# A change to a kernel

A Trainium2 kernel in raw Bass. Each change is traced through the code before it is run; then its result is given, and at the end why.

## The inputs

From the reference program:

~~~python
kernel_name = 'mk_xattn_ffn_d4_seqx_r8_c213b9'
~~~

The reference program's inputs, by name, type and shape:

~~~text
x: float32 [32, 64, 128]
ctx_1024: float32 [32, 64, 128]
_lenS2: int32 [32]
mask_BxS2_bk0: bool [32, 64]
L0_xattn_igate_w: float32 [4, 384]
L0_xattn_igate_b: float32 [4]
L0_xattn_fgate_w: float32 [4, 384]
L0_xattn_fgate_b: float32 [4]
L0_xattn_out_w: float32 [128]
L0_ffn_router_w: float32 [8, 128]
L0_ffn_w1: float32 [8, 256, 128]
L0_ffn_b1: float32 [8, 256]
L0_ffn_w2: float32 [8, 128, 256]
L0_ffn_b2: float32 [8, 128]
L1_xattn_Wq: float32 [128, 1024]
L1_xattn_Wk: float32 [128, 1024]
L1_xattn_Wv: float32 [128, 1024]
L1_xattn_Wo: float32 [1024, 128]
L1_xattn_q_norm_w: float32 [64]
L1_xattn_k_norm_w: float32 [64]
L1_ffn_gate_w: float32 [8, 128]
L1_ffn_up_w: float32 [8, 128, 128]
L1_ffn_up_b: float32 [8, 128]
L1_ffn_down_w: float32 [8, 128, 128]
L1_ffn_down_b: float32 [8, 128]
L1_ffn_sh_up_w: float32 [128, 128]
L1_ffn_sh_up_b: float32 [128]
L1_ffn_sh_down_w: float32 [128, 128]
L1_ffn_sh_down_b: float32 [128]
L2_xattn_sa_wq: float32 [128, 1024]
L2_xattn_sa_wk: float32 [128, 1024]
L2_xattn_sa_wv: float32 [128, 1024]
L2_xattn_sa_wo: float32 [1024, 128]
L2_xattn_sa_bo: float32 [128]
L2_xattn_ca_wq: float32 [128, 1024]
L2_xattn_ca_wk: float32 [128, 1024]
L2_xattn_ca_wv: float32 [128, 1024]
L2_xattn_ca_wo: float32 [1024, 128]
L2_xattn_ca_bo: float32 [128]
L2_xattn_ln1_g: float32 [128]
L2_xattn_ln1_b: float32 [128]
L2_xattn_ln2_g: float32 [128]
L2_xattn_ln2_b: float32 [128]
L2_xattn_ln3_g: float32 [128]
L2_xattn_ln3_b: float32 [128]
L2_xattn_fc1_w: float32 [128, 512]
L2_xattn_fc1_b: float32 [512]
L2_xattn_fc2_w: float32 [512, 128]
L2_xattn_fc2_b: float32 [128]
L2_ffn_ternary_weight: int32 [128, 128]
L2_ffn_bias: float32 [128]
L2_ffn_act_scale: float32 []
L3_xattn_Wq: float32 [128, 128]
L3_xattn_bq: float32 [128]
L3_xattn_Wk: float32 [128, 128]
L3_xattn_bk: float32 [128]
L3_xattn_Wv: float32 [128, 128]
L3_xattn_bv: float32 [128]
L3_xattn_Wo: float32 [128, 128]
L3_xattn_bo: float32 [128]
L3_ffn_W_in: float32 [128, 512]
L3_ffn_b_in: float32 [512]
L3_ffn_W_out: float32 [512, 128]
L3_ffn_b_out: float32 [128]
~~~

## The kernel

This version passes the check below. Parts that the changes do not touch are left out, as marked.

~~~python
from contextlib import ExitStack
import concourse.bass as bass
from concourse import mybir
F32 = mybir.dt.float32
I32 = mybir.dt.int32
U32 = mybir.dt.uint32
U8 = mybir.dt.uint8
ALU = mybir.AluOpType
ACT = mybir.ActivationFunctionType
AX = mybir.AxisListType.X
ABSMAX = bass.bass_isa.ReduceOp.absmax
P = 128
B, S, D = 32, 64, 128
T = B * S
TILES = T // P
PAIRS = TILES // 2
PT = 2 * P
# ... lines 18 to 34 left out
WIDTH = sum(n for _, n in SECTIONS)
ROWS = ["out_w", "sa_bo", "ca_bo", "ln1_g", "ln1_b", "ln2_g", "ln2_b", "ln3_g", "ln3_b", "fc2_b",
        "tern_b", "l3_bo", "l3_bout"]
class Stage:
    def __init__(self, index, units, before, sems, reps=PAIRS, ring=6, shift=0, banks=None):
        self.index, self.units, self.reps, self.shift, self.banks = index, units, reps, shift, banks
        self.names = [n for n, _ in units]
# ... lines 42 to 44 left out
        self.per = {e: sum(1 for _, k in units if k == e) for e in "av"}
        self.ring = ring
    def bank(self, name):
        if self.banks:
            return self.banks[name]
        return (self.names.index(name) + self.shift) % self.ring
# ... lines 51 to 55 left out
    def _emptied(self, p, j, back):
        e = self.units[j][1]
        order = sum(1 for _, k in self.units[:j + 1] if k == e)
# ... lines 59 to 73 left out
def build_program(nc, wpack, x_in, ctxT_in, rows_in, moeb_in, lens_in, mask_in, tern_in, scale_in, out,
                  layers=8):
    es = ExitStack()
    with es:
# ... lines 78 to 89 left out
        x_all = sb("x_all", [P, TILES, D])
        xT_all = sb("xT_all", [P, T])
        ctxT_all = sb("ctxT_all", [P, T])
        tok_all = sb("tok_all", [P, TILES, D])
        neg_len = sb("neg_len", [P, T])
        neg_mask = sb("neg_mask", [P, T])
        rows = sb("rows", [P, len(ROWS), D])
        moeb = sb("moeb", [9, 2, D])
        ternw = sb("ternw", [P, D])
        ident = sb("ident", [P, P])
        xs = sb("xs", [P, PT])
        cs = sb("cs", [P, PT])
        xn = sb("xn", [P, 2, D])
        xr = sb("xr", [P, 2, D])
        st = sb("st", [P, 2, 6])
        mv = sb("mv", [P, 2, 2])
        var = sb("var", [P, 2])
        rstd = sb("rstd", [P, 2])
# ... lines 108 to 130 left out
        eps = sb("eps", [P, 1])
        big = es.enter_context(nc.psum_tensor("banks", [P, 8, 512], F32))
        def bank(i):
            return big[:, i, :]
        ybank = bank(6)[:, 0:PT].rearrange("p (u d) -> p u d", u=2)
# ... lines 136 to 138 left out
        tern_i = work[:, 11008:11008 + D].bitcast(I32)
        def row(name, n=2):
            i = ROWS.index(name)
            return rows[:, i:i + 1, :].to_broadcast([P, n, D])
        def pair(ap3, p):
            return ap3[:, bass.ds(2 * p, 2), :]
# ... lines 145 to 158 left out
        xn_ready = sem("xn_ready")
# ... lines 160 to 163 left out
        var_ready = sem("var_ready")
# ... lines 165 to 249 left out
            def at(self, p, k):
                return self.sem, p * self.n + k
        main = (st[:], mv[:], var[:], rstd[:])
        inner = (small[:, 0:12].rearrange("p (u n) -> p u n", u=2), small[:, 12:16].rearrange("p (u n) -> p u n", u=2),
# ... lines 254 to 260 stand in the diff
            v.drain()
# ... lines 262 to 274 stand in the diff
        for s in [first] + run:
            per = {ffn2: 2, lstm: 1}.get(s, 1)
            if s in (hid3, out3):
                per = 0
            roots[s] = (count, per)
            count += 4 if s is first else per * PAIRS
        def root(s, p, k):
            return p * roots[s][1] + (roots[s][0] + k)
        def take_root(g, s, p, k):
            take_root_of(g, root(s, p, k), main)
        def take_root_of(g, value, held):
            g.wait_ge(var_ready, value)
            _, _, var, rstd = held
            g.tensor_tensor(rstd, var, nhalf[:, 0:2], ALU.pow).then_inc(rstd_ready, 1)
        def store_normed(v, s, p):
            pass
        def turn_normed(pe, g, read=None):
            pe.wait_ge(xn_ready, g)
            pe.wait_ge(xt_stored, g)
            for u in range(2):
                ins = pe.transpose(xtbank[:, u * P:(u + 1) * P], xn[:, u, :], ident[:])
                if read and u == 0:
                    ins.then_inc(read, 1)
            ins.then_inc(xt_filled, 1)
# ... lines 299 to 304 left out
        def g_of(s, p):
            return p + PAIRS * stages_run.index(s)
# ... lines 307 to 339 left out
        normed = (xn, xr)
# ... lines 341 to 363 left out
        def first_vector(v):
            def stats(c):
                v.wait_ge(x_in_done[c // 2], 16)
                for t in range(4 * c, 4 * c + 4):
                    v.bn_stats(st16[:, t, :], x_all[:, t, :])
# ... lines 369 to 372 left out
                v.tensor_scalar(var16[:, 4 * c:4 * c + 4], mv16[:, 4 * c:4 * c + 4, 1], 1e-5, None, ALU.add) \
                    .then_inc(var_ready, 1)
            def apply(p):
# ... lines 376 to 378 left out
                for u in range(2):
                    t = 2 * p + u
                    ins = v.tensor_scalar(normed[p % 2][:, u, :], x_all[:, t, :], mv16[:, t, 0:1], rstd16[:, t:t + 1],
                                          ALU.subtract, ALU.mult)
                ins.then_inc(xn_ready, 1)
# ... lines 384 to 387 left out
            v.tensor_tensor(fold, ident[0:64, 0:32], ident[0:64, 32:64], ALU.add)
# ... lines 389 to 404 left out
            v.scalar_tensor_tensor(out=lstm_center.rearrange("p (h e) -> p h e", h=4),
                                   in0=quarter[:, :, None].to_broadcast([P, 4, 32]), scalar=-1.0 / 32,
                                   in1=ident[:].rearrange("p (h e) -> p h e", h=4), op0=ALU.mult, op1=ALU.add) \
                .then_inc(center_made, 1)
            v.wait_ge(rest_in, 96)
            v.tensor_scalar(lstm_ow.rearrange("p (u d) -> p u d", u=2), row("out_w"), 1.0, None, ALU.add) \
# ... lines 411 to 418 left out
            v.tensor_tensor(neg_len[:].rearrange("p (b k) -> p b k", k=S),
                            iseq[:, None, :].to_broadcast([P, B, S]),
                            lensf[:, :, None].to_broadcast([P, B, S]), ALU.is_ge)
# ... lines 422 to 431 left out
        def first_tensor(pe):
            gw = w("gates").rearrange("p (k g d h) -> p k g d h", k=3, g=2, d=2)
            def gates(p):
                pe.wait_ge(xt_stored, p + 2)
                for u in range(2):
                    f, t = (2 * p + u) // 8, (2 * p + u) % 8
                    for k in range(2):
                        bk = gates_banks[f][:, 0:P].rearrange("p (g d t h) -> p g d t h", g=2, d=2, t=8)
                        ins = pe.matmul(bk[:, :, :, t, :],
                                        (ctxT_all if k else xT_all)[:, PT * p + P * u:PT * p + P * u + P],
# ... lines 442 to 444 left out
            def gates_turned(f):
                pe.wait_ge(gates_taken, f + 1)
                for k in range(2):
                    ins = pe.transpose(rows_bank[:, PT * k + P * f:PT * k + P * f + P],
                                       lstm_t[:, P * f + 64 * k:P * f + 64 * k + 64], ident[:])
                ins.then_inc(rows_filled, 1)
            pe.wait_ge(ident_made, 1)
            for p in range(PAIRS):
                pe.wait_ge(xn_ready, p + 1)
                if p >= 2:
                    pe.wait_ge(xt_stored, p)
                for u in range(2):
                    ins = pe.transpose(turn_banks[p % 2][:, u * P:(u + 1) * P], normed[p % 2][:, u, :], ident[:])
# ... lines 458 to 467 left out
        def lstm_tensor(pe):
            s = lstm
            def values(p):
                if p:
                    pe.wait_ge(*v_taken.at(p - 1, 1))
                for u in range(2):
                    c = PT * p + P * u
                    ins = pe.matmul(v_bank[:, u * P:(u + 1) * P], ctxT_all[:, c:c + P], lstm_center, start=True,
                                    stop=True)
                ins.then_inc(v_filled.sem, 1)
            def products(p):
# ... lines 479 to 481 left out
                for u in range(2):
                    for b in range(2):
                        c = (2 * u + b) * S
                        for g, name in enumerate("ab"):
                            bk = bank(s.bank(f"q{name}{p}"))
                            ins = pe.matmul(bk[b * S:(b + 1) * S, u * P:(u + 1) * P],
                                            ctxT_all[g * S:(g + 1) * S, PT * p + c:PT * p + c + S],
# ... lines 489 to 523 left out
            for f in range(2):
                ins = pe.transpose(em_bank[:, 32 * f:32 * f + 32], lstm_m[0:32, P * f:P * f + P], ident[0:32, 0:32])
            ins.then_inc(em_filled, 1)
            for p in range(PAIRS):
# ... lines 528 to 534 left out
                if p >= 2:
                    turn_normed(pe, g_of(s, p) - 1)
        def lstm_tensor_late(pe):
            turn_normed(pe, g_of(lstm, PAIRS - 1))
        def lstm_scalar(act):
# ... lines 540 to 549 left out
            act.activation(lstm_z, rows_bank[:, PT:2 * PT], ACT.Identity, bias=w("gate_bias")[0:64, 1:2])
            act.activation(lstm_ig, rows_bank[:, 0:PT], ACT.Identity, bias=w("gate_bias")[0:64, 0:1]) \
# ... lines 552 to 556 left out
            act.activation(lstm_e, lstm_e, ACT.Ln, bias=1.0).then_inc(ln_made, 1)
# ... lines 558 to 576 left out
        def lstm_vector(v, opening):
# ... lines 578 to 604 left out
            def scale(p):
# ... lines 606 to 608 left out
                v.tensor_tensor(lstm_n[p % 2].rearrange("p (g e) -> p g e", e=32),
                                bank(s.bank(f"n{p}"))[:, 0:264].rearrange("p (g e) -> p g e", e=33)[:, :, 0:32],
                                lstm_hq[:, :, None].to_broadcast([P, 8, 32]), ALU.mult).then_inc(dve_emptied, 1)
                v.drain().then_inc(scaled.sem, 1)
            def residual(p):
                v.wait_ge(*weighted.at(p, 1))
                v.tensor_tensor(pair(x_all, p), lstm_w[p % 2], pair(x_all, p), ALU.add)
                v.drain()
                norm_stats(v, pair(x_all, p))
            def ending(p):
                v.wait_ge(xt_filled, g_of(s, p) + BUMP)
                norm_apply(v, pair(x_all, p), xn, root(s, p, 1)).then_inc(xn_ready, 1)
# ... lines 621 to 624 left out
            v.scalar_tensor_tensor(out=lstm_lf, in0=lstm_z, scalar=0.0, in1=lstm_e, op0=ALU.min, op1=ALU.subtract)
# ... lines 626 to 629 left out
            v.tensor_tensor(lstm_g, lstm_ig, lstm_cs, ALU.subtract).then_inc(g_made, 1)
# ... lines 631 to 633 left out
            for f in range(2):
                v.tensor_tensor(lstm_rhs[32:64, f, :, :, :],
                                lstm_G[32:64, P * f:P * f + P].rearrange("p (b q) -> p b q", b=2)[:, :, None, :]
                                .to_broadcast([32, 2, 4, S]),
                                neg_hsel[32:64, None, :, None].to_broadcast([32, 2, 4, S]), ALU.mult) \
# ... lines 639 to 658 left out
        def lstm_pool(g):
            s = lstm
            def queries(p):
# ... lines 662 to 664 left out
                g.tensor_tensor(lstm_q[p % 2], cols(xT_all, p)[:, None, :].to_broadcast([P, 2, PT]),
                                qmask[:, :, None].to_broadcast([P, 2, PT]), ALU.mult)
                g.drain().then_inc(staged, 1)
            def spread(p):
                g.wait_ge(g_made, 1)
                f, t = p // 4, 2 * (p % 4)
                g.tensor_tensor(lstm_lhs[0:32, 2 * p:2 * p + 2, :],
                                lstm_g[0:32, None, P * f:P * f + P].to_broadcast([32, 2, P]),
                                tsel[0:32, t:t + 2, None].to_broadcast([32, 2, P]), ALU.mult)
                g.drain().then_inc(lhs_made.sem, 1)
            def selectors(f, lo, hi):
                g.tensor_copy(lstm_lhs[64:128, 8 * f + lo:8 * f + hi, :].rearrange("p t (b k) -> p (t b) k", b=2),
                              ident[64:128, None, 64:128].to_broadcast([64, 2 * (hi - lo), S]))
                g.drain()
                g.tensor_copy(lstm_lhs[32:64, 8 * f + lo:8 * f + hi, :],
                              tsel[32:64, lo:hi, None].to_broadcast([32, hi - lo, P]))
                g.drain()
            g.wait_ge(selectors_made, 1)
            g.tensor_copy(lstm_rhs[64:128].rearrange("p f b h q -> p (f b h) q"),
                          causal[64:128, None, :].to_broadcast([64, 16, S]))
            g.drain()
            g.tensor_copy(lstm_rhs[0:32].rearrange("p f b h q -> p (f b) h q"),
                          hsel[0:32, None, :, None].to_broadcast([32, 4, 4, S]))
# ... lines 688 to 721 left out
        def moe(s):
# ... lines 723 to 726 left out
            dnw = w("m0_down").rearrange("p (c f) -> p c f", f=D)
            def tensor(pe):
# ... lines 729 to 735 left out
                def part(ring, i, p):
                    g = g_of(s, p)
                    pe.wait_ge(staged, g + 1 - PAIRS)
                    for name in ring.names:
# ... lines 740 to 750 left out
                        elif name == "combT":
                            for u in range(2):
                                ins = pe.transpose(bk[0:8, u * P:(u + 1) * P], comb[:, u, 0:8], ident[:])
# ... lines 754 to 758 left out
                        else:
# ... lines 760 to 762 left out
                            for u in range(2):
                                for e in range(2):
                                    for c in range(2):
                                        k = 2 * (2 * j + e) + c
                                        ins = pe.matmul(bk[:, (2 * u + e) * D:(2 * u + e + 1) * D],
# ... lines 768 to 774 left out
                        if name == "down2":
                            turn_normed(pe, g)
                        if name == "down3":
                            pe.wait_ge(*ring.emptied(i, "combT"))
                            for u in range(2):
                                ins = pe.matmul(ybank[:, u, :], combT[0:8, u * P:(u + 1) * P], moeb[0:8, 0, :],
# ... lines 781 to 788 left out
            def scalar(act):
                def part(ring, i, p):
                    for name in ring.names:
# ... lines 792 to 801 left out
                        for c in range(2):
                            ins = act.activation(hT[:, 2 * j + c, :], bank(ring.bank(name))[:, c * PT:(c + 1) * PT],
                                                 ACT.Gelu, bias=w("m0_upb")[:, 2 * j + c:2 * j + c + 1])
# ... lines 805 to 853 left out
            def ending(v, p):
                v.wait_ge(xt_filled, g_of(s, p) + BUMP)
                norm_apply(v, pair(x_all, p), xn, root(s, p, 1)).then_inc(xn_ready, 1)
# ... lines 857 to 893 left out
        def moe_shared(s):
# ... lines 895 to 1014 left out
            def vector_steps(v):
# ... lines 1016 to 1055 left out
                def sum_up(p):
                    v.wait_ge(y_filled, p + yb(s))
                    v.tensor_tensor(pair(x_all, p), ybank, pair(x_all, p), ALU.add).then_inc(y_taken.sem, 1)
                    v.drain()
                    norm_stats(v, pair(x_all, p))
                def ending(p):
# ... lines 1062 to 1064 left out
                    v.tensor_tensor(pair(tok_all, p), xn[:], row("sa_bo"), ALU.add).then_inc(xn_ready, 1)
# ... lines 1066 to 1088 left out
                def main():
# ... lines 1090 to 1115 left out
        def soft_in(v, s, i, p, u, neg, h):
# ... lines 1117 to 1135 left out
            for half in range(2):
                v.tensor_tensor(every[:, 8 * half:8 * half + 8, :],
                                bank(s.bank(f"s{u}{half}")).rearrange("p (g k) -> p g k", k=S),
                                mxs[:, u, 8 * half:8 * half + 8, None].to_broadcast([P, 8, S]), ALU.subtract) \
# ... lines 1140 to 1144 left out
        def soft_out(v, p, u, h):
# ... lines 1146 to 1151 left out
            v.tensor_tensor(every, every, rs[:, u, :, None].to_broadcast([P, 16, S]), ALU.mult) \
                .then_inc(h["prob"].sem, 1)
        def probs_turned(pe, s, i, p, u, ready):
            pe.wait_ge(*ready.at(p, u + 1))
            for half in range(2):
                name = f"p{u}{half}"
                pe.wait_ge(*s.bank_free(i, name))
                for c in range(4):
                    ins = pe.transpose(bank(s.bank(name))[:, c * P:(c + 1) * P],
                                       sm[:, u, 512 * half + c * P:512 * half + (c + 1) * P], ident[:])
# ... lines 1162 to 1167 left out
        def attention(tag, s, wq, wk, wv, wo, group, neg, end):
            h = {k: Handoff(f"{tag}_{k}", 2) for k in ("arg", "exp", "prob")}
# ... lines 1170 to 1174 left out
            wo = w(wo).rearrange("p (c f) -> p c f", f=D)
# ... lines 1176 to 1216 left out
            def make_gains(v):
                v.wait_ge(weights_in[group], 16)
                v.memset(head_sum, 0.0)
                for k in range(2):
                    v.tensor_scalar(gains[:, k, :], ident[:], w("a1_norm")[:, k:k + 1], None, ALU.mult)
                v.drain()
                for m in range(4):
                    ins = v.tensor_copy(head_sum[:, m, :, 2 * m:2 * m + 2], parity[:, None, :].to_broadcast([P, 2, 2]))
                ins.then_inc(gains_made, 1)
            def project(pe, ring, i, p, c):
                wt, src = (wq, xT_all) if c < 4 else (wk, ctxT_all)
                settle(pe)
                pe.wait_ge(*first_free(ring, i, f"qk{c}"))
                for j in range(2):
                    ins = pe.matmul(bank(ring.bank(f"qk{c}"))[:, j * PT:(j + 1) * PT],
                                    wt[:, 2 * (c % 4) + j, :], cols(src, p), start=True, stop=True)
# ... lines 1233 to 1295 left out
            def tensor(pe, follow):
# ... lines 1297 to 1332 left out
                def result(taken):
                    for u in range(2):
# ... lines 1335 to 1337 left out
                        for c in range(8):
                            ins = pe.matmul(ybank[:, u, :], oT[:, u, c, :], wo[:, c, :], start=(c == 0),
                                            stop=(c == 7))
                    ins.then_inc(y_filled, 1)
                def part(ring, i, p, last=True):
# ... lines 1343 to 1363 left out
                    if ring is s.body:
                        roots_spread(pe, ring, i, p + 1, 1)
                        values(pe, ring, i, p + 1)
                        turn_normed(pe, g_of(s, p), inputs_used)
                    else:
                        turn_normed(pe, g_of(s, p))
# ... lines 1370 to 1381 left out
            def head_roots_made(act, ring, i):
                act.wait_ge(banks_filled, ring.filled(i, "sums"))
                act.activation(head_roots, bank(ring.bank("sums"))[:, 0:PT], ACT.Ln, bias=eps[:, 0:1],
# ... lines 1385 to 1471 left out
        def plain_attention(tag, s, wq, wk, wv, wo, source, neg, end):
            h = {k: Handoff(f"{tag}_{k}", 2) for k in ("arg", "exp", "prob")}
            wq, wk, wv = (w(n).rearrange("p (c f) -> p c f", f=P) for n in (wq, wk, wv))
            wo = w(wo).rearrange("p (c f) -> p c f", f=D)
            keys_all, vsrc = (xT_all, xs) if source == "x" else (ctxT_all, cs)
# ... lines 1477 to 1488 left out
            def project(pe, ring, i, p):
                pe.wait_ge(xt_stored, g_of(s, p) + 2 - PAIRS)
                for c in range(8):
                    wt, src = (wq, xT_all) if c < 4 else (wk, keys_all)
                    settle(pe)
                    pe.wait_ge(*ring.bank_free(i, f"qk{c}"))
                    for j in range(2):
                        ins = pe.matmul(bank(ring.bank(f"qk{c}"))[:, j * PT:(j + 1) * PT],
                                        wt[:, 2 * (c % 4) + j, :], cols(src, p), start=True, stop=True)
                    ins.then_inc(banks_filled, 1)
            def projected(act, ring, i):
                for c in range(8):
                    act.wait_ge(banks_filled, ring.filled(i, f"qk{c}"))
                    dst = (qT if c < 4 else kT)[:, 2 * (c % 4):2 * (c % 4) + 2, :]
                    act.activation(dst.rearrange("p c t -> p (c t)"), bank(ring.bank(f"qk{c}")), ACT.Copy) \
# ... lines 1504 to 1511 left out
            def tensor(pe, follow):
# ... lines 1513 to 1555 left out
                def result(ring, i, prefix):
                    for u in range(2):
                        settle(pe)
                        pe.wait_ge(*ring.emptied(i, f"{prefix}o{u}1"))
                        for c in range(8):
                            ins = pe.matmul(ybank[:, u, :], oT[:, u, c, :], wo[:, c, :], start=(c == 0),
                                            stop=(c == 7))
                    ins.then_inc(y_filled, 1)
                def part(ring, i, p):
# ... lines 1565 to 1590 left out
                    turn_normed(pe, g_of(s, p))
# ... lines 1592 to 1631 left out
            def vector(v, follow):
                def softmax_in(ring, i, p):
                    for u in range(2):
                        for half in range(2):
                            v.wait_ge(banks_filled, ring.filled(i, f"s{u}{half}"))
                            v.tensor_tensor(sm[:, u, 512 * half:512 * half + 512].rearrange("p (c k) -> p c k", k=P),
                                            bank(ring.bank(f"s{u}{half}")).rearrange("p (c k) -> p c k", k=P),
                                            cols(neg, p)[:, None, u * P:(u + 1) * P].to_broadcast([P, 4, P]), ALU.add) \
                                .then_inc(dve_emptied, 1)
                    v.drain()
                    for u in range(2):
# ... lines 1643 to 1645 left out
                        v.tensor_tensor(every, every, mxs[:, u, :, None].to_broadcast([P, 16, S]), ALU.subtract) \
# ... lines 1647 to 1655 left out
                    elif hid3 in run:
                        (weight_scales if s is satt else quantise_weights)(v)
                steps2(v, part)
                v.drain()
                follow(v)
# ... lines 1661 to 1668 stand in the diff
                v.tensor_tensor(pair(x_all, p), ybank, pair(x_all, p), ALU.add)
                v.drain()
                norm_stats(v, pair(x_all, p))
            def second_part(v, s, p):
                v.wait_ge(xt_filled, g_of(s, p) + BUMP)
                norm_apply(v, pair(x_all, p), xn, root(s, p, 1)).then_inc(xn_ready, 1)
            return first_part, second_part
# ... lines 1676 to 1688 stand in the diff
            for u in range(2):
                v.scalar_tensor_tensor(t[:, u, :], t[:, u, :], mv[:, u, 0:1], rows[:, ROWS.index(gain), :],
                                       ALU.subtract, ALU.mult)
        def end_decoder(gain, shift, bias):
            def first_part(v, s, p, read=None):
                v.wait_ge(y_filled, p + yb(s))
                ins = v.tensor_tensor(xr[:], ybank, pair(tok_all, p), ALU.add)
# ... lines 1696 to 1698 left out
                norm_stats(v, xr)
                centred_scaled(v, xr, main, gain)
            def second_part(v, s, p):
                v.drain()
                v.wait_ge(xt_filled, g_of(s, p) + BUMP)
                v.wait_ge(rstd_ready, root(s, p, 1))
                for u in range(2):
                    ins = v.scalar_tensor_tensor(xn[:, u, :], xr[:, u, :], rstd[:, u:u + 1],
                                                 rows[:, ROWS.index(shift), :], ALU.mult, ALU.add)
                ins.then_inc(xn_ready, 1)
                if s is catt:
                    v.tensor_tensor(pair(x_all, p), pair(x_all, p), row("ln3_b"), ALU.add)
                v.drain()
                v.tensor_tensor(pair(tok_all, p), xn[:], row(bias), ALU.add)
            return first_part, second_part
# ... lines 1714 to 1716 left out
        xd = work[:, 8192:8192 + 2 * D].rearrange("p (u d) -> p u d", u=2)
# ... lines 1718 to 1724 left out
        def tern_root(p):
            return roots[ffn2][0] + (24 if isinstance(p, int) and p == PAIRS - 1 else 3 * p + 5)
        def outer_turn(p):
            return g_of(ffn2, 0) + (1 if isinstance(p, int) and p == 0 else 2 * p)
        def tern_turn(p):
# ... lines 1730 to 1735 stand in the diff
            up_product(pe, ffn2, p, w("fc1"), cols(xT_all, p))
        def ffn_tensor_head(pe):
            pe.wait_ge(act_emptied, ffn2.base["a"])
            ffn_up(pe, 0)
        def ffn_tensor(pe):
# ... lines 1741 to 1756 left out
            turn_normed(pe, g_of(s, 0))
            ffn_up(pe, 1)
            down(1)
            turn_normed(pe, outer_turn(0))
# ... lines 1761 to 1763 left out
            turn_normed(pe, outer_turn(1))
            with pe.Fori(2, PAIRS - 1) as p:
                ffn_up(pe, p + 1)
                turn_normed(pe, tern_turn(p - 2))
                ternary(p - 1)
# ... lines 1769 to 1776 stand in the diff
            ternary(PAIRS - 1)
        def up_product(pe, s, p, weights, src):
            wv = weights.rearrange("p (c f) -> p c f", f=P)
            for j in range(2):
                pe.wait_ge(*s.bank_free(p, f"up{j}"))
                for i in range(2):
                    ins = pe.matmul(bank(s.bank(f"up{j}"))[:, i * PT:(i + 1) * PT], wv[:, 2 * j + i, :], src[:],
                                    start=True, stop=True)
                ins.then_inc(banks_filled, 1)
        def down_product(pe, weights, hidden, y=None):
            y = ybank if y is None else y
            wv = weights.rearrange("p (c f) -> p c f", f=D)
# ... lines 1789 to 1795 left out
        def ffn_scalar(act):
            s = ffn2
            def hidden(p):
                for j in range(2):
                    act.wait_ge(banks_filled, s.filled(p, f"up{j}"))
                    for i in range(2):
                        ins = act.activation(ffn_hT[:, 2 * j + i, :], bank(s.bank(f"up{j}"))[:, i * PT:(i + 1) * PT],
                                             ACT.Gelu, bias=w("fc1b")[:, 2 * j + i:2 * j + i + 1])
                    ins.then_inc(act_emptied, 1)
            def store_rounded(p):
                act.wait_ge(xt_filled, outer_turn(p) + BUMP)
                act.activation(tz, xtbank, ACT.Identity, bias=actscale[:, 2:3], scale=actscale[:, 1:2]) \
# ... lines 1808 to 1828 left out
        def ffn_vector(v):
            s = ffn2
            def product_added(p):
                v.wait_ge(y_filled, p + yb(s))
                v.tensor_tensor(xd, ybank, pair(tok_all, p), ALU.add).then_inc(y_read.sem, 1)
                v.drain()
                norm_stats(v, xd, inner)
                centred_scaled(v, xd, inner, "ln3_g")
            def stream_added(p):
                v.drain()
                v.wait_ge(rstd_ready, inner_root(p))
                for u in range(2):
                    here = x_all[:, bass.ds(2 * p + u, 1), :]
                    v.scalar_tensor_tensor(here, xd[:, u:u + 1, :], inner[3][:, u:u + 1], here, ALU.mult, ALU.add)
                v.drain()
                norm_stats(v, pair(x_all, p))
            def outer(p):
                v.wait_ge(xt_filled, outer_turn(p) - 1 + BUMP)
                norm_apply(v, pair(x_all, p), xn, outer_root(p)).then_inc(xn_ready, 1)
            def clipped(p):
                v.wait_ge(xt_stored, outer_turn(p) + 1)
                v.tensor_scalar(tz, tz, ROUND, -127.0, ALU.subtract, ALU.max)
                v.drain()
                v.tensor_scalar(tz, tz, 127.0, actscale[:, 0:1], ALU.min, ALU.mult).then_inc(tern_ready.sem, 1)
            def ternary_added(p):
                v.drain()
                v.wait_ge(*tern_filled.at(p, 1))
                v.tensor_tensor(pair(x_all, p), tbank, pair(x_all, p), ALU.add)
                v.drain()
                norm_stats(v, pair(x_all, p), third)
            def last_norm(p):
                v.wait_ge(xt_filled, tern_turn(p) - 1 + BUMP)
                norm_apply(v, pair(x_all, p), xn, tern_root(p), third).then_inc(xn_ready, 1)
# ... lines 1862 to 1882 left out
            v.tensor_copy(vx[:, :, 16:18], parity[:, None, :].to_broadcast([P, 32, 2]))
# ... lines 1884 to 1889 left out
        def ffn_pool(g):
            take_root_of(g, inner_root(0), inner)
            take_root_of(g, outer_root(0), main)
            with g.Fori(1, PAIRS) as p:
                take_root_of(g, inner_root(p), inner)
                take_root_of(g, outer_root(p), main)
# ... lines 1896 to 1910 left out
        end3 = end_residual("l3_bout")
# ... lines 1912 to 1923 left out
        def att3_queries(pe, ring, i, p):
# ... lines 1925 to 1929 left out
            pe.matmul(bk[:, PT:2 * PT], w("l3_wk"), cols(ctxT_all, p), start=True, stop=True) \
# ... lines 1931 to 1946 left out
        def att3_probs_turned(pe, ring, i, p, u, read=None):
            pe.wait_ge(*h3["exp"].at(p, u + 1))
            for half in range(2):
# ... lines 1950 to 1952 left out
                for c in range(4):
                    ins = pe.transpose(bank(ring.bank(name))[:, c * P:(c + 1) * P],
                                       sm[:, u, 512 * half + c * P:512 * half + (c + 1) * P], ident[:])
# ... lines 1956 to 1958 left out
        def att3_tensor(pe):
# ... lines 1960 to 1974 left out
            def heads_turned(ring, i, source):
                settle(pe)
                pe.wait_ge(*ring.emptied(i, source))
                for u in range(2):
                    ins = pe.transpose(obank[:, u * P:(u + 1) * P], o3[:, u, :], ident[:])
                ins.then_inc(turned_filled.sem, 1)
            def result(p):
                settle(pe)
                pe.wait_ge(*turned_taken.at(p, 1))
                for u in range(2):
                    ins = pe.matmul(ybank[:, u, :], o3T[:, u * P:(u + 1) * P], w("l3_wo"), start=True, stop=True)
                ins.then_inc(y_filled, 1)
            def values(ring, i, p):
# ... lines 1988 to 1992 left out
                for c in range(4):
                    for half in range(2):
                        ins = pe.matmul(bank(ring.bank("v"))[half * S:(half + 1) * S, c * D:(c + 1) * D],
                                        cs[:, c * S:(c + 1) * S], w("l3_wv"), start=True, stop=True)
                ins.then_inc(banks_filled, 1)
            def part(ring, i, p, turn):
# ... lines 1999 to 2014 left out
                if turn:
                    settle(pe)
                    turn_normed(pe, g_of(s, p) - 1)
                settle(pe)
                values(ring, i, p)
                if ring is s.one:
                    turn_normed(pe, g_of(s, p))
                settle(pe)
                att3_probs_turned(pe, ring, i, p, 1, inputs_used)
                if ring is not s.epi:
# ... lines 2025 to 2033 stand in the diff
            part(s.body, 0, 1, False)
            with pe.Fori(2, PAIRS - 1) as p:
                part(s.body, p - 1, p, True)
            part(s.epi, 0, PAIRS - 1, True)
        def att3_queries_taken(act, ring, i):
            act.wait_ge(banks_filled, ring.filled(i, "qk"))
            bk = bank(ring.bank("qk"))
            act.activation(q3, bk[:, 0:PT], ACT.Identity, bias=w("l3_qkvb")[:, 0:1])
            act.activation(k3, bk[:, PT:2 * PT], ACT.Identity, bias=w("l3_qkvb")[:, 1:2]) \
                .then_inc(act_emptied, 1)
        def att3_scalar(act):
            s = att3
            def heads_taken(p):
                act.wait_ge(*turned_filled.at(p, 1))
                act.activation(o3T, obank, ACT.Identity, bias=w("l3_qkvb")[:, 2:3]).then_inc(turned_taken.sem, 1)
            def part(ring, i, p, turn):
# ... lines 2050 to 2056 left out
                if turn:
# ... lines 2058 to 2069 left out
        def att3_pool(g, ring, i):
            g.wait_ge(*ring.emptied(i, "qk"))
            for u in range(2):
                g.tensor_tensor(kx[:, 2 * u:2 * u + 2, :, :],
                                k3[:, u * P:(u + 1) * P].rearrange("p (b k) -> p b k", b=2)[:, :, None, :]
                                .to_broadcast([P, 2, 8, S]),
                                headmask8[:, None, :, None].to_broadcast([P, 2, 8, S]), ALU.mult) \
                    .then_inc(h3["spread"].sem, 1)
        def att3_vector(v):
            s = att3
            def divided(ring, i, name):
# ... lines 2081 to 2084 left out
                v.tensor_tensor(o3.rearrange("p u (c a e) -> p (u c) a e", a=2, e=8),
                                heads[:, :, 0:16].rearrange("p g (a e) -> p g a e", a=2),
                                rs3[:, :, :, None].to_broadcast([P, 16, 2, 8]), ALU.mult).then_inc(dve_emptied, 1)
            def values(ring, i, p):
                v.tensor_tensor(pair(x_all, p), pair(x_all, p), row("l3_bo"), ALU.add)
                v.wait_ge(banks_filled, ring.filled(i, "v"))
                v.tensor_tensor(vx[:, :, 0:16].rearrange("p g (a e) -> p g a e", a=2),
                                bank(ring.bank("v")).rearrange("p (g a e) -> p g a e", a=2, e=8),
                                parity[:, None, :, None].to_broadcast([P, 32, 2, 8]), ALU.mult) \
                    .then_inc(dve_emptied, 1)
                v.drain().then_inc(h3["values"].sem, 1)
            def part(ahead, j, ring, i, p, turn):
                v.drain()
                soft_in(v, ahead, j, p, 0, None, h3)
                divided(ring, i, "o")
                if turn:
                    end3[1](v, s, p - 2)
                soft_in(v, ring, i, p, 1, None, h3)
                end3[0](v, s, p - 1)
                values(ring, i, p)
            values(s.one, 0, 0)
            part(s.one, 0, s.body, 0, 1, False)
            with v.Fori(2, PAIRS - 1) as p:
                part(s.body, p - 2, s.body, p - 1, p, True)
            part(s.body, PAIRS - 3, s.epi, 0, PAIRS - 1, True)
            end3[1](v, s, PAIRS - 2)
            divided(s.epi, 0, "o_last")
            end3[0](v, s, PAIRS - 1)
            end3[1](v, s, PAIRS - 1)
        hid = work[:, 0:4 * T].rearrange("p (c t) -> p c t", c=4)
        hqs = [work[:, 4 * T + 1024 * k:4 * T + 1024 * k + 4 * PT].rearrange("p (c t) -> p c t", c=4) for k in range(2)]
        wsc = w("m0_up")[:, 0:1536]
        q_ready = Handoff("q_ready", 1) if layers == 8 else None
        hq_ready = Handoff("hq_ready", 1) if layers == 8 else None
        amax_asked = sem("amax_asked")
        amax_given = sem("amax_given")
        LAST = PAIRS * (len(run) - 1)
        def round16(v, ap, src, sc):
            v.tensor_scalar(ap, src, sc, ROUND, ALU.mult, ALU.add)
            v.drain()
            return v.tensor_scalar(ap, ap, ROUND, -32768.0, ALU.subtract, ALU.max)
# ... lines 2126 to 2131 stand in the diff
                for c in range(4):
                    pe.wait_ge(*s.bank_free(d, f"up{c}"))
                    pe.matmul(bank(s.bank(f"up{c}")), wv[:, c, :], xT_all[:, 2 * PT * d:2 * PT * d + 2 * PT],
                              start=True, stop=True).then_inc(banks_filled, 1)
        def hid3_scalar(act):
# ... lines 2137 to 2139 left out
            for d in range(PAIRS // 2):
                for c in range(4):
                    act.wait_ge(banks_filled, s.filled(d, f"up{c}"))
                    act.activation(hid[:, c, 2 * PT * d:2 * PT * d + 2 * PT], bank(s.bank(f"up{c}")), ACT.Gelu,
                                   bias=w("l3_inb")[:, c:c + 1]).then_inc(act_emptied, 1)
# ... lines 2145 to 2157 left out
        def quantise_weights(v):
            wo4 = w("l3_out").rearrange("p (c f) -> p c f", f=D)
# ... lines 2160 to 2168 left out
            v.tensor_scalar(w("l3_in"), w("l3_in"), ROUND, -128.0, ALU.subtract, ALU.max)
            v.tensor_scalar(w("l3_out"), w("l3_out"), ROUND, -128.0, ALU.subtract, ALU.max)
# ... lines 2171 to 2179 left out
        def hid3_vector(v):
            s = hid3
            early = T - PT
            v.wait_ge(xt_stored, LAST)
            v.tensor_reduce(amax[:, 4:5], xT_all[:, 0:early], AX, ALU.max, apply_absolute_value=True)
            v.wait_ge(xt_stored, LAST + 1)
            v.tensor_reduce(amax[:, 5:6], xT_all[:, early:T], AX, ALU.max, apply_absolute_value=True)
            v.drain()
            v.tensor_reduce(amax[:, 0:1], amax[:, 4:6], AX, ALU.max).then_inc(amax_asked, 1)
            v.wait_ge(amax_given, 2)
            scales(v, amax[:, 1:2], amax[:, 2:3], amax[:, 3:4], 32767.0)
            def quantised(d):
                part = xT_all[:, 2 * PT * d:2 * PT * d + 2 * PT]
                round16(v, part, part, amax[:, 2:3])
                v.drain()
                v.tensor_scalar(part, part, 32767.0, amax[:, 3:4], ALU.min, ALU.mult).then_inc(q_ready.sem, 1)
            def maxima(d):
# ... lines 2197 to 2216 left out
        hq_scale_known = sem("hq_scale_known")
        def out3_scalar(act):
            act.wait_ge(hq_scale_known, 1)
            for p in range(1, PAIRS):
                units = hid[:, :, PT * p:PT * p + PT]
# ... lines 2222 to 2227 stand in the diff
                    ins = pe.matmul(ybank[:, u, :], hqs[0][:, c, u * P:(u + 1) * P], wv[:, c, :], start=(c == 0),
                                    stop=(c == 3))
            ins.then_inc(y_filled, 1)
            for p in range(1, PAIRS):
                pe.wait_ge(hq_ready.sem, p + 2)
                down_product(pe, w("l3_out"), hqs[p % 2], (ybank, xtbank.rearrange("p (u d) -> p u d", u=2))[p % 2])
        def out3_vector(v):
# ... lines 2235 to 2240 left out
            def rounding(p):
                v.wait_ge(*hq_scaled.at(p - 1, 1))
                v.tensor_scalar(hqs[p % 2], hid[:, :, PT * p:PT * p + PT], ROUND, ROUND, ALU.add, ALU.subtract)
                v.drain()
                v.tensor_scalar(hqs[p % 2], hqs[p % 2], -32768.0, 32767.0, ALU.max, ALU.min).then_inc(hq_ready.sem, 1)
            def output(p):
                v.wait_ge(y_filled, p + yb(s))
                y = (ybank, xtbank.rearrange("p (u d) -> p u d", u=2))[p % 2]
                v.scalar_tensor_tensor(pair(x_all, p), y, amax[:, 3:4], pair(x_all, p), ALU.mult, ALU.add) \
# ... lines 2250 to 2279 left out
        def stage_inputs(g, s, p):
# ... lines 2281 to 2285 left out
            if s in (att1, catt, att3):
                g.tensor_copy(cs[:], cols(ctxT_all, p))
# ... lines 2288 to 2307 left out
        def _(sp):
            for i in range(2):
                sp.dma_start(x_all[:, 8 * i:8 * i + 8, :],
# ... lines 2311 to 2313 left out
            for i in range(5):
                a = wcol[bounds[i]][0]
                z = wcol[bounds[i + 1]][0] if bounds[i + 1] else WIDTH
                if i == 1:
                    sp.dma_start(ctxT_all[:], ctxT_in).then_inc(ctx_in_done, 16)
# ... lines 2319 to 2325 left out
            if layers < 8:
                sp.wait_ge(xn_ready, PAIRS * len(stages_run))
                sp.dma_start(out.rearrange("(t p) d -> p t d", p=P), x_all[:]).then_inc(out_stored, 16)
                sp.wait_ge(out_stored, 16)
            else:
                with sp.Fori(0, PAIRS) as p:
                    sp.wait_ge(out_ready, p + 1)
                    sp.dma_start(out[bass.ds(PT * p, PT), :].rearrange("(u p) d -> p u d", p=P),
                                 pair(x_all, p)).then_inc(out_stored, 16)
                sp.wait_ge(out_stored, 16 * PAIRS)
        @block.gpsimd
        def _(g):
            def first_root(c):
                g.wait_ge(var_ready, c + 1)
                g.tensor_tensor(rstd16[:, 4 * c:4 * c + 4], var16[:, 4 * c:4 * c + 4], nhalf[:, 0:4], ALU.pow) \
                    .then_inc(rstd_ready, 1)
            g.memset(ident[:], 0.0)
# ... lines 2343 to 2349 left out
            g.affine_select(out=ident[:], in_=ident[:], compare_op=ALU.not_equal, fill=1.0, base=0,
# ... lines 2351 to 2470 left out
        def _(v):
            v.memset(parity[:], 0.0)
            v.memset(eps[:], 1e-5)
# ... lines 2474 to 2492 left out
        def _(act):
# ... lines 2494 to 2500 left out
        def _(pe):
# ... lines 2502 to 2508 left out
def pack(i):
# ... lines 2510 to 2542 left out
    moeb = np.zeros((9, 2, D), np.float32)
# ... lines 2544 to 2546 left out
    ctx = a["ctx_1024"].reshape(T, D)
    return {
        "wpack": np.concatenate([parts[n] for n, _ in SECTIONS], axis=1),
        "x_in": a["x"].reshape(T, D), "ctxT_in": ctx.T,
# ... lines 2551 to 2555 left out
def kernel(**inputs):
# ... lines 2557 to 2562 left out
    out = nc.dram_tensor("out", (T, D), F32, kind="ExternalOutput").ap()
    build_program(nc, *aps, out, layers=LAYERS)
    r = run_bass_kernel_spmd(nc, [arrays], core_ids=[0])
    return r.results[0]["out"].reshape(B, S, D)
~~~

## The check

Each version is built for the chip and then run in the instruction-level simulator with its race detector on. The run must end, and the outputs must be finite and agree with the reference within bounds. A version can fail by a data race, a semaphore race, a deadlock, NaN or inf, wrong values, a read of memory that it has not written, or a refusal by the build. The simulator fills memory that was never written with NaN and refuses most reads of bytes that still belong to an earlier tile.

## Change 1, to the kernel above

~~~diff
--- before.py
+++ after.py
@@ -254,7 +254,7 @@
                  small[:, 16:18], small[:, 18:20])
         third = (small[:, 64:76].rearrange("p (u n) -> p u n", u=2), small[:, 76:80].rearrange("p (u n) -> p u n", u=2),
                  small[:, 80:82], small[:, 82:84])
-        def norm_stats(v, src, held=main):
+        def norm_stats(v, src, held=main, shared=False):
             st, mv, var, _ = held
             for u in range(2):
                 v.bn_stats(st[:, u, :], src[:, u, :])
@@ -262,13 +262,16 @@
             for u in range(2):
                 v.bn_aggr(mv[:, u, :], st[:, u, :])
             v.drain()
-            v.tensor_scalar(var, mv[:, :, 1], 1e-5, None, ALU.add).then_inc(var_ready, 1)
+            if shared:
+                v.tensor_tensor(var, mv[:, :, 1], eps[:].to_broadcast([P, 2]), ALU.add).then_inc(var_ready, 1)
+            else:
+                v.tensor_scalar(var, mv[:, :, 1], 1e-5, None, ALU.add).then_inc(var_ready, 1)
         def norm_apply(v, src, dst, value, held=main):
             _, mv, _, rstd = held
             v.wait_ge(rstd_ready, value)
             for u in range(2):
-                ins = v.tensor_scalar(dst[:, u, :], src[:, u, :], mv[:, u, 0:1], rstd[:, u:u + 1],
-                                      ALU.subtract, ALU.mult)
+                ins = v.scalar_tensor_tensor(dst[:, u, :], src[:, u, :], mv[:, u, 0:1],
+                                             rstd[:, u:u + 1].to_broadcast([P, D]), ALU.subtract, ALU.mult)
             return ins
         roots = {}
         count = 0
@@ -1661,8 +1664,6 @@
                 end[0](v, s, PAIRS - 1, y_read.sem if s is catt else None)
                 end[1](v, s, PAIRS - 1)
             return tensor, scalar, vector, None, (tensor_head, scalar_head, None)
-        def keep_stream(v, p, bias):
-            v.tensor_tensor(pair(x_all, p), xr[:], row(bias), ALU.add)
         def end_in_place():
             def first_part(v, s, p):
                 v.wait_ge(y_filled, p + yb(s))
@@ -1676,13 +1677,13 @@
         def end_residual(bias):
             def first_part(v, s, p):
                 v.wait_ge(y_filled, p + yb(s))
-                v.tensor_tensor(xr[:], ybank, pair(x_all, p), ALU.add)
-                v.drain()
-                keep_stream(v, p, bias)
-                norm_stats(v, xr)
+                v.tensor_tensor(pair(x_all, p), ybank, pair(x_all, p), ALU.add)
+                v.drain()
+                norm_stats(v, pair(x_all, p), shared=True)
             def second_part(v, s, p):
                 v.wait_ge(xt_filled, g_of(s, p) + BUMP)
-                norm_apply(v, xr, xn, root(s, p, 1)).then_inc(xn_ready, 1)
+                norm_apply(v, pair(x_all, p), xn, root(s, p, 1)).then_inc(xn_ready, 1)
+                v.tensor_tensor(pair(x_all, p), pair(x_all, p), row(bias), ALU.add)
             return first_part, second_part
         def centred_scaled(v, t, held, gain):
             _, mv, _, _ = held
@@ -1730,6 +1731,9 @@
             return g_of(ffn2, 0) + (2 * p + 3 if not isinstance(p, int) or p < PAIRS - 2 else p + 9)
         def bias_row(pe, y, name):
             pe.matmul(y, ones[:], rows[0:1, ROWS.index(name), :], start=True, stop=False)
+        def keep_busy(pe, k, n):
+            for _ in range(n):
+                pe.matmul(bank(k), ident[:], ctxT_all[:, 0:2 * PT], start=True, stop=True)
         def ffn_up(pe, p):
             settle(pe)
             pe.wait_ge(xt_stored, g_of(ffn2, p) + 2 - PAIRS)
@@ -1769,8 +1773,10 @@
                 down(p + 1)
                 turn_normed(pe, outer_turn(p))
             att3_queries(pe, att3.pro, 0, 0)
+            keep_busy(pe, 3, 1)
             turn_normed(pe, tern_turn(PAIRS - 3))
             ternary(PAIRS - 2)
+            keep_busy(pe, 3, 2)
             turn_normed(pe, outer_turn(PAIRS - 1))
             att3_scores(pe, att3.pro, 0, 0, 0)
             turn_normed(pe, tern_turn(PAIRS - 2))
@@ -2025,9 +2031,9 @@
                     settle(pe)
                     att3_scores(pe, ring, i, p + 1, 0)
                 else:
-                    turn_normed(pe, g_of(s, p))
                     pe.wait_ge(*ring.emptied(i, "p11"))
                     heads(ring, i, p, "o_last")
+                    turn_normed(pe, g_of(s, p))
                     heads_turned(ring, i, "o_last")
                     result(p)
             part(s.one, 0, 0, False)
@@ -2126,6 +2132,7 @@
         def hid3_tensor(pe):
             s = hid3
             turn_normed(pe, LAST)
+            keep_busy(pe, 5, 3)
             wv = w("l3_in").rearrange("p (c f) -> p c f", f=P)
             for d in range(PAIRS // 2):
                 pe.wait_ge(q_ready.sem, d + 1)
@@ -2222,6 +2229,7 @@
                 act.activation(units, units, ACT.Copy, scale=amax[:, 2:3]).then_inc(hq_scaled.sem, 1)
         def out3_tensor(pe):
             wv = w("l3_out").rearrange("p (c f) -> p c f", f=D)
+            keep_busy(pe, 5, 3)
             for u in range(2):
                 pe.wait_ge(hq_ready.sem, u + 1)
                 for c in range(4):
~~~

### Trace

1. Hunks in diff order.
- `norm_stats` gains `shared`, which forms `var` by `tensor_tensor` of `mv[:, :, 1]` and `eps`. The increment of `var_ready` stays.
- `norm_apply` becomes `scalar_tensor_tensor`, with `rstd` as a broadcast tensor operand.
- `keep_stream` is deleted.
- `end_residual` sums into `pair(x_all, p)` instead of `xr`. The bias add moves behind the normalisation.
- `keep_busy` is new: n matmuls of `ident` by `ctxT_all[:, 0:512]` into one PSUM bank, without waits or increments.
- The ffn tail calls it on bank 3, once and then twice.
- The last att3 part issues `turn_normed` after `heads(..., "o_last")`.
- `hid3_tensor` and `out3_tensor` each call `keep_busy(pe, 5, 3)`.

2. `norm_apply` operands. `dst[:, u, :]` and `src[:, u, :]` are [128,128], `mv[:, u, 0:1]` is [128,1], and `rstd[:, u:u + 1].to_broadcast([P, D])` is [128,128]. The positional order out, in0, scalar, in1, op0, op1 matches `centred_scaled`. The result is (x - mean) * rstd, as before. Everything starts at partition 0, so the two SBUF tensor inputs share a quadrant, and the Trainium skill's VectorE hang needs two different ones. `rstd` comes from GpSimd's pow, and `v.wait_ge(rstd_ready, value)` stands in front of the read. The `main` and `third` forms are both two columns wide, so they are covered.

3. `shared=True`. `mv[:, :, 1]` is [128,2], and `eps[:].to_broadcast([P, 2])` is [128,2]. Who writes `eps`? `v.memset(eps[:], 1e-5)`, at the start of the vector block, on the same engine. `norm_stats` drains twice before the read, so even an early memset has landed. The constant is the same 1e-5. `mv` is written by `bn_aggr` with `v.drain()` after it.

4. `end_residual`, arithmetic. Before: xr = y + x, x = xr + bias, xn = norm(xr). After: x = y + x, xn = norm(x), x = x + bias. The bias stays outside the normalised value, and the order of additions is the same. The in-place sum has identical input and output patterns. One operand is in PSUM (`ybank`) and one in SBUF, so the one-PSUM-input limit holds.

5. Does the pipeline disturb x between the two halves? In att3, part p=1 runs `end3[0](0)` and then `values(1)`, which adds `l3_bo` to pair 1. Part p=2 runs `end3[1](0)`, `end3[0](1)`, `values(2)`. A middle trip p=4 runs `end3[1](2)`, `end3[0](3)`, `values(4)`. The last, p=7, runs `end3[1](5)`, `end3[0](6)`, `values(7)`, and then the tail runs `end3[1](6)`, `divided`, `end3[0](7)`, `end3[1](7)`. Pair k is touched only by its own halves between them. `mv` is single, but `end3[1](k)` always precedes `end3[0](k+1)`.

6. Does anything read the biased x too soon? The new add has no drain after it. `norm_apply` only reads x, so the add is a write behind a read in DVE order. The next use of pair 7 is `output` in out3, behind `hid3_vector` with its `v.drain()` calls. Earlier pairs have drains from `norm_stats` in between. The `layers < 8` DMA waits only for `xn_ready`, which now precedes the bias add. The printed 8-layer path waits for `out_ready`, raised during out3, so that hazard does not bear on it. `LAYERS` is not printed.

7. Deleted `keep_stream`: its only printed caller was `end_residual`. Lines 1696-1698 in `end_decoder` are left out. The printed `if s is catt:` add of `ln3_b` works on x directly and needs no helper. No printed call remains. Dropping the writes to `xr` removes hazards and leaves no printed reader expecting the residual there.

8. The `turn_normed` move, p=7. It waits for `xn_ready` at g_of(att3,7), meaning pair 6 is normalised by `end3[1](6)`. Did `heads("o_last")` lean on that wait to know that `values(7)` was done? The body of `heads` is left out. `part(s.body, 0, 1, False)` skips its turn, which suggests that heads for pair 0 has its own wait on `h3["values"]`. The `p11` wait is kept in front of heads. `ybank` is written by `result(7)`, still after the turn, so pair 6's y has been read.

9. Could that move deadlock? DVE's `end3[1](6)` needs an earlier turn and a root, neither behind heads. `divided("o_last")` follows it and needs heads, now issued earlier. `end3[1](7)` needs the pair-6 turn, which precedes `result(7)`. The PE wait on `xn_ready` is met by `end3[1](6)` without o_last. No cycle appears.

10. `keep_busy` operands: lhsT is 128x128 fp32, rhs is 128x512 fp32, and the output is [128,512] fp32, exactly one 2 KiB bank. `start=True` clears that bank's bits only. `ident` and `ctxT_all` are both filled long before. att3 still reads `ctxT_all`, and no printed write replaces it.

11. Bank 5 at hid3. `turn_normed(pe, LAST)` waits for all att3 normalisations, so every DVE read of an att3 bank is finished. ACT's `p11` copies were waited for by `emptied(i, "p11")`, and its `obank` read precedes y. Bank 5 is quiet there. `ybank` is bank 6. `xtbank`'s definition is unseen, though rings run modulo 6.

12. Bank 5 at out3. ACT may still be reading hid3's last banks if nothing ahead of `out3_tensor` waits; inside it no wait stands in front. `hid3` has up0 to up3. By `(index + shift) % ring`, the defaults give banks 0 to 3, clear of 5. The constructor is left out, so the shift is not confirmed. out3's own outputs use `ybank` and `xtbank`.

13. Bank 3 in the ffn tail. The calls follow `att3_queries(pro)` and `ternary(PAIRS - 2)`. Live there are the qk bank (ACT reads it), `tbank` (DVE reads it) and perhaps the last up banks. If any of these were bank 3, an unguarded write would collide or destroy data. The assignments of ffn2, att3.pro and `tbank` are left out. ffn2 needs two up banks, att3.pro one qk and two score banks, and `tbank` one more; six ring banks leave room for a spare. Later users of bank 3 on PE come in queue order and open with their own start.

14. Weighing. The arithmetic, the semaphore counts and the operand rules all close. The riskiest access is `keep_busy(pe, 3, ...)` without a wait, which rests on unprinted bank maps; second is the same on bank 5 in out3. For bank 5 in hid3 the closing line is `turn_normed(pe, LAST)`. For the new in-place x, the closing facts are DVE order and the drains of `norm_stats`. The forecast is a pass; if it fails, a PSUM race on bank 3 is the likeliest way.

Verdict before the run: it passes the check (chance of passing: 80 in 100).

### Result

The version failed with a data race.

~~~text
RaceCondition: Single-core race (core 0)
WRITE(x_all) without proper synchronization with prior op READ(x_all) which is DVE instruction #1660, but this WRITE is only synchronized with DVE instructions through #1658.
Prior Instruction I-2679 : DVE TensorScalarPtr out=[dt.float32@xn_set:[[256, 128], [1, 128]]] in=[dt.float32@x_all_set:R[DVE_tmp_2686][[2048, 128], [1, 128]], dt.float32@mv_set:[[4, 128], [1, 1]], dt.float32@rstd_set:[[2, 128], [0, 128]]] op0=AluOpType.subtract reverse0=False op1=AluOpType.mult reverse1=False apply_transpose=False is_tensor_scalar_addr=False is_scalar_tensor_tensor=True is_tensor_tensor_scan=False negate_second_output=False 
Current Instruction I-2695 : DVE TensorTensor out=[dt.float32@x_all_set:R[DVE_tmp_2686][[2048, 128], [1, 256]]] in=[dt.float32@x_all_set:R[DVE_tmp_2686][[2048, 128], [1, 256]], dt.float32@rows_set+1536:[[1664, 128], [0, 2], [1, 128]]] op=AluOpType.add 
~~~

## Trying a fix

The message names a write after a read on DVE alone. The prior instruction, #1660, is a `scalar_tensor_tensor` from `norm_apply`: it reads `x_all` and writes `xn`. The current one adds `rows` at offset 1536, which is 12 * 128, the row `l3_bout`, in place on `x_all` under the same register. Both stand in `second_part` of `end_residual`, where the change put the bias add straight behind `norm_apply`. The write is ordered only through #1658. Step 6 saw this pair but let queue order stand for completion. The former `keep_stream` wrote `x_all` while `norm_apply` read `xr`, so no such pair existed. A repair must complete both `norm_apply` reads before the add; a drain between them does so and keeps the bias outside the norm. The other printed in-place sums have a drain or a wait before the next use.

~~~diff
--- before.py
+++ after.py
@@ -1684,4 +1684,5 @@
                 v.wait_ge(xt_filled, g_of(s, p) + BUMP)
                 norm_apply(v, pair(x_all, p), xn, root(s, p, 1)).then_inc(xn_ready, 1)
+                v.drain()
                 v.tensor_tensor(pair(x_all, p), pair(x_all, p), row(bias), ALU.add)
             return first_part, second_part
~~~

The drain finishes both reads of the pair before the bias add overwrites it, in the loop and in the tail. It carries no increment, so `xn_ready` and all counts stay, and it waits only for earlier DVE work, so it adds no deadlock. Pair 7 is next read behind the drains of `hid3_vector`. The remaining risk is a hidden fault in `keep_busy` on bank 5 or in the moved `turn_normed`, which rest partly on left-out lines. A pass is likely. Chance of passing: 87 in 100.

The patched version passed the check.

The pass confirms that ordering `norm_apply`'s reads before the bias add cures the fault; the patched version was not run on a chip. The drain is real order at the one place that lacked it, and the in-place sum, `keep_busy` and the moved `turn_normed` all stay. The run showed no second fault.

## Why change 1 failed

The deciding rule comes from the message: queue order does not count as order for a DVE write after a DVE read. Before the change the read that preceded `keep_stream`'s write was the sum of `ybank` and x, and a `v.drain()` stood between the two.

On a chip harm is unlikely. The Trainium skill calls the VectorE queue strict FIFO, and its measured same-engine fault is a read after a write.

The trace in hindsight. Step 6 rested the add behind the reads of `norm_apply` on DVE order alone, which the check does not accept. Step 14 carried that conclusion on as "DVE order and the drains of `norm_stats`". Those drains run before `norm_apply` or in a later `first_part`, and none lies between the read and the add.

Step 13 miscounted: two up banks, one qk bank, two score banks and `tbank` make six, so by its own count six ring banks leave no spare.

The bank 3 race suspected in steps 13 and 14 was not reported, and the patched version keeps those `keep_busy` calls and passes.

To carry over. When a change makes a raw VectorE sequence read a buffer in one instruction and overwrite the same bytes in a later one, look for a drain between the last read and the overwrite, or a wait that the read's completion satisfies; this checker does not accept VectorE queue order alone for a write after a read.
